# A change to a kernel

A Trainium2 kernel in raw Bass. Each change is traced through the code before it is run; then its result is given, and at the end why.

## The inputs

From the reference program:

~~~python
kernel_name = 'mk_conv_attn_hybrid_d4_conv_nhwc128_c0e06e'
~~~

The reference program's inputs, by name, type and shape:

~~~text
x: float32 [4, 64, 64, 128]
L0_conv_w_qkv: float32 [128, 384]
L0_conv_b_qkv: float32 [384]
L0_conv_w_dw: float32 [384, 1, 3, 3]
L0_conv_b_dw: float32 [384]
L0_conv_pconv_off_w: float32 [4, 32, 32, 3, 3]
L0_conv_w_off: float32 [4, 18, 128]
L0_conv_b_off: float32 [4, 18]
L0_conv_pconv_mask_w: float32 [32, 32, 3, 3]
L0_conv_w_mask: float32 [9, 128]
L0_conv_b_mask: float32 [9]
L0_conv_w_proj: float32 [128, 128]
L0_conv_b_proj: float32 [128]
L1_conv_w_qkv: float32 [128, 384]
L1_conv_w_out: float32 [128, 128]
L1_conv_b_out: float32 [128]
L1_conv_ln_scale: float32 [128]
L2_attn_Wq: float32 [128, 128]
L2_attn_bq: float32 [128]
L2_attn_Wk: float32 [128, 128]
L2_attn_bk: float32 [128]
L2_attn_Wv: float32 [128, 128]
L2_attn_bv: float32 [128]
L2_ffn_gate_w: float32 [64, 128]
L2_ffn_gate_b: float32 [64]
L2_ffn_weight1: float32 [64, 129, 512]
L2_ffn_weight2: float32 [64, 513, 128]
L3_attn_W: float32 [384, 128]
L3_attn_b: float32 [384]
L3_ffn_sigma: float32 [16]
L3_ffn_phi: float32 [4096, 16]
L3_ffn_M_u: float32 [4, 3, 128, 128]
L3_ffn_M_phi_plus: float32 [4, 16, 128, 128]
L3_ffn_M_phi_minus: float32 [4, 16, 128, 128]
L3_ffn_log_weights: float32 [4]
L3_ffn_gumbel: float32 [4]
~~~

## The kernel

This version passes the check below. Parts that the changes do not touch are left out, as marked.

~~~python
from contextlib import ExitStack
import numpy as np
import concourse.bass as bass
from concourse import mybir
F32 = mybir.dt.float32
F32R = mybir.dt.float32r
U32 = mybir.dt.uint32
I32 = mybir.dt.int32
ALU = mybir.AluOpType
ACT = mybir.ActivationFunctionType
AX = mybir.AxisListType.X
P = 128
BATCH, H, W, C = 4, 64, 64, 128
N = H * W
NT = N // P
# ... lines 16 to 21 left out
NG = N // 512
# ... lines 23 to 25 left out
SIZES = 4
FILTERS, LAGS = 16, 3
CH = 64
FREQ = 64
def bcast(row, n):
    return row.unsqueeze(0).broadcast_to([n, row.shape[0]])
class Stage:
    passed = None
    def __init__(self, nc, ctx, name):
        self.nc, self.ctx, self.name, self.sems = nc, ctx, name, []
        ctx.callback(self.close)
    def close(self):
        if self.sems:
            self.nc.all_engine_barrier()
            self.nc.clear_and_free_semaphores(self.sems)
            self.nc.all_engine_barrier()
    def gates(self):
        if Stage.passed is None or Stage.passed[0] is not self.nc:
            Stage.passed = (self.nc, self.nc.alloc_semaphore("passed"))
        return [Stage.passed[1]] * 5
    def sb(self, name, shape, dt=F32):
        return self.ctx.enter_context(self.nc.sbuf_tensor(f"{self.name}_{name}", shape, dt))
    def psum(self, name, shape):
        return self.ctx.enter_context(self.nc.psum_tensor(f"{self.name}_{name}", shape, F32))
    def sem(self, name):
        self.sems.append(self.nc.alloc_semaphore(f"{self.name}_{name}"))
        return self.sems[-1]
class Chain:
    def __init__(self, eng, sem, gate, base=0):
        self.eng, self.sem, self.gate, self.base, self.n = eng, sem, gate, base, 0
    def __call__(self, instruction):
        self.n += 1
        instruction.then_inc(self.sem, 1)
        hold(self.eng, self.sem, self.base + self.n, self.gate)
# ... lines 60 to 83 left out
def first_layers(nc, A, x, x_chan, records, meta, mid, mid_chan, out):
    AHEAD = 4
    RING, HT = 4, GT // 2
# ... lines 87 to 89 left out
    with ExitStack() as ctx:
        st = Stage(nc, ctx, "l01")
# ... lines 92 to 115 left out
        bq_s = st.sb("bq", [P, 3])
# ... lines 117 to 137 left out
        total = st.sb("total", [P, GROUPS])
# ... lines 139 to 155 left out
        ps_s = st.psum("pss", [P, 512])
# ... lines 157 to 179 left out
        s_const = st.sem("const")
# ... lines 181 to 215 left out
        s_exp = st.sem("exp")
# ... lines 217 to 219 left out
        s_dve = st.sem("dve")
# ... lines 221 to 285 left out
        def after(jobs, kind, at=NG - 1):
# ... lines 287 to 305 left out
        block = ctx.enter_context(nc.Block())
# ... lines 307 to 310 left out
        def shift(eng, pieces, sem=a_shift):
# ... lines 312 to 398 left out
            for dst, src in ((id_s, A["ident"]), (cx_s, A["cx"]), (base_s, A["base"]), (cy_s, A["cy"]), (ct_s, A["ctile"])):
# ... lines 400 to 742 left out
        def _(dve):
# ... lines 744 to 1028 left out
            next(side)
# ... lines 1030 to 1041 stand in the diff
        wq_s = st.sb("wq", [P, C])
        wk_s = st.sb("wk", [P, C])
        wv_s = st.sb("wv", [P, C])
# ... lines 1045 to 1060 left out
        peak = st.sb("peak", [P, 1])
        total = st.sb("total", [P, 1])
# ... lines 1063 to 1068 left out
        ps_s = st.psum("pss", [P, 512])
# ... lines 1070 to 1075 stand in the diff
        s_var = st.sem("var")
        s_std = st.sem("std")
        s_one = st.sem("one")
        s_two = st.sem("two")
# ... lines 1080 to 1082 left out
        s_peak = st.sem("peak")
        s_exp = st.sem("exp")
        s_pick = st.sem("pick")
        s_pool = st.sem("pool")
        s_rows = st.sem("rows")
        s_fixed = st.sem("fixed")
# ... lines 1089 to 1096 left out
        s_pooled = st.sem("pooled")
        s_dve = st.sem("dve")
# ... lines 1099 to 1110 left out
        AT = {(kind, b, g): n for n, (kind, b, g, _) in enumerate(jobs)}
        def taken(n, who):
            return sum(j[3] == who for j in jobs[:n + 1])
        ROUND = {key: i + 1 for i, key in enumerate((("one", 0), ("one", 1), ("two", 0), ("one", 2), ("two", 1), ("one", 3), ("two", 2), ("two", 3)))}
        block = ctx.enter_context(nc.Block())
        def tiles(dram, b):
# ... lines 1117 to 1122 stand in the diff
                sp.dma_start(b3_s[:, i:i + 1], src).then_inc(s_const, 16)
            for i, src in enumerate((bk, bv)):
# ... lines 1125 to 1133 stand in the diff
            pe.wait_ge(s_const, 10 * 16)
            for n, (kind, b, g, _) in enumerate(jobs):
# ... lines 1136 to 1139 left out
                if g == 0:
# ... lines 1141 to 1148 left out
                    if kind == "pt":
# ... lines 1150 to 1158 stand in the diff
                    for t in range(4):
                        i = 4 * g + t
                        last = pe.matmul(bank[:, t * P:t * P + P], chan[b % 2][:, i * P:i * P + P], wkv[:, :], start=True, stop=True)
# ... lines 1162 to 1169 left out
                if kind == "gram":
# ... lines 1171 to 1178 left out
                    pe.matmul(ps_s[:, P:2 * P], rep[:, :], id_s[:, :], start=True, stop=True).then_inc(s_scaled, 1)
                if kind == "pt" and g == NG - 1:
                    pe.wait_ge(s_act, taken(n, "act"))
                    if b:
# ... lines 1183 to 1194 stand in the diff
            def exponent(pair):
# ... lines 1196 to 1201 stand in the diff
                if g == 0 and kind == "u2":
                    root(ROUND["two", b])
                if g == 0 and kind == "log" and b < 2:
# ... lines 1205 to 1237 left out
        def _(pool):
            pool.memset(ones[:, :], 1.0).then_inc(s_fixed, 1)
            pool.wait_ge(s_const, 10 * 16)
            pool.wait_ge(s_rows, 32)
            step = Chain(pool, s_pl, s_gate[1])
            step(pool.tensor_tensor(both[:, :], b3_s[:, 1:2], b3_s[:, 2:3], ALU.mult))
            pool.tensor_scalar(both[:, :], both[:, :], float(N), None, ALU.mult).then_inc(s_fixed, 1)
            step(pool.tensor_tensor(rows[:, 0, :], rows[:, 0, :], wv_s[:, :], ALU.mult))
            step(pool.tensor_tensor(rows[:, 1, :], rows[:, 1, :], wk_s[:, :], ALU.mult))
            step(pool.tensor_tensor(cross[:, :], rows[:, 0, :], rows[:, 1, :], ALU.add))
            for b in range(BATCH):
                pool.wait_ge(s_gram, b + 1)
                step(pool.tensor_scalar(prod[:, :], cross[:, :], gram[:, C:C + 1], None, ALU.mult))
                pool.wait_ge(s_halfc, b + 1)
                step(pool.tensor_tensor(half[:, :], half[:, :], wv_s[:, :], ALU.mult))
                step(pool.tensor_tensor(prod[:, :], prod[:, :], half[:, :], ALU.add))
                pool.sem_inc(s_prod, 1)
                pool.wait_ge(s_kv, b + 1)
                step(pool.tensor_scalar(diag[:, :], id_s[:, :], kv[:, :], None, ALU.mult))
                step(pool.tensor_tensor(bkv[:, :], kv[:, :], b3_s[:, 0:1], ALU.mult))
                step(pool.tensor_copy(rep[:, :], bkv[:, :].broadcast_to([P, P])))
# ... lines 1259 to 1269 stand in the diff
                    ins = dve.bn_aggr(lmv[:, t, :], lst[:, t, :])
                step(ins)
                step(dve.tensor_scalar(lve[:, :], lmv[:, :, 1], 1e-5, None, ALU.add))
                dve.sem_inc(s_var, 1)
                dve.wait_ge(s_std, ROUND[kind, b])
                inverse_root(dve, step, lrt[:, :], lve[:, :], lsc[:, :])
                if value:
                    dve.wait_ge(ready, value)
                for t in range(NT):
                    ins = dve.tensor_scalar(dst[:, t, 0:C], src[:, t, :], lmv[:, t, 0:1], lrt[:, t:t + 1], ALU.subtract, ALU.mult)
# ... lines 1280 to 1298 stand in the diff
                logit = picks[:, pair, :]
                dve.wait_ge(s_act, taken(AT["log", 2 * pair + 1, NG - 1], "act"))
                step(dve.tensor_reduce(peak[:, :], logit, AX, ALU.max))
                step(dve.tensor_scalar(peak[:, :], peak[:, :], -1.0, None, ALU.mult))
                dve.sem_inc(s_peak, 1)
            def answered(pair):
# ... lines 1305 to 1312 left out
                dve.sem_inc(s_pick, 1)
            def summed(pair):
                dve.wait_ge(s_pool, pair * 2 + 2)
                for h in range(2):
# ... lines 1317 to 1323 stand in the diff
                folded(b)
# ... lines 1325 to 1333 left out
                    summed(0)
# ... lines 1335 to 1347 stand in the diff
        sel = st.sb("sel", [EXPERTS, EXPERTS, 32])
        act_h = [st.sb(f"act_h{i}", [P, HCH, P]) for i in range(2)]
# ... lines 1350 to 1354 left out
        ps_t = [st.psum(f"pst{i}", [P, 512]) for i in range(2)]
        ps_o = [st.psum(f"pso{i}", [P, C]) for i in range(2)]
        ps = ps_h + ps_t
# ... lines 1358 to 1365 stand in the diff
        s_tc = st.sem("tc")
        s_o = st.sem("o")
        s_oc = st.sem("oc")
        s_res = st.sem("res")
        s_job = st.sem("job")
        s_add = st.sem("add")
        s_out = st.sem("out")
        JOBS = NT // 2
        block = ctx.enter_context(nc.Block())
        def tiles(dram, b):
            return dram[b, :, :].rearrange("(t p) c -> p t c", p=P)
        @block.sync
        def _(sp):
# ... lines 1379 to 1407 stand in the diff
            pe.wait_ge(s_pad, 3)
            def hidden(q):
# ... lines 1410 to 1415 left out
                for j in range(4):
                    mm = pe.matmul(ps_h[q % 2][32 * j:32 * j + 32, :], pool_s[:, 4 * q + j, :], w1_s[r][:, j, :],
# ... lines 1418 to 1426 left out
            def answer(q):
# ... lines 1428 to 1434 left out
                for k in range(HCH):
                    for j in range(4):
                        mm = pe.matmul(ps_o[q % 2][32 * j:32 * j + 32, :], act_t[q % 2][:, k, 32 * j:32 * j + 32], w2_s[r][:, j, k, :],
                                       start=False, stop=k == HCH - 1, tile_position=(0, 32 * j))
                mm.then_inc(s_o, 1)
            for q in range(QUADS + 2):
                if q < QUADS:
                    hidden(q)
                if 1 <= q <= QUADS:
                    turn(q - 1)
# ... lines 1445 to 1453 stand in the diff
                        i = 2 * g + t
                        mm = pe.matmul(ps[n % 4][:, t * 2 * C:t * 2 * C + 2 * C], pick[:, pair, i * P:i * P + P],
                                       res[:, 2 * pair:2 * pair + 2, :].rearrange("p b c -> p (b c)"), start=True, stop=True)
                    mm.then_inc(s_job, 1)
        @block.scalar
        def _(act):
            for q in range(QUADS):
                act.wait_ge(s_h, q + 1)
                if q >= 2:
# ... lines 1463 to 1468 stand in the diff
        @block.vector
        def _(dve):
# ... lines 1471 to 1475 left out
            def copy(q):
                dve.wait_ge(s_t, q + 1)
                if q >= 2:
                    dve.wait_ge(s_o, q - 1)
                dve.tensor_copy(act_t[q % 2][:, :, :].rearrange("p k m -> p (k m)"), ps_t[q % 2][:, :]).then_inc(s_tc, 1)
# ... lines 1481 to 1571 stand in the diff
        k_t = st.sb("k_t", [P, NT, C])
# ... lines 1573 to 1581 left out
        fresh = k_t
        unit = k_t
        scr_q = att[:, :, :].rearrange("p t k -> p (t k)")
        scr_k = state[:, :, :].rearrange("p t c -> p (t c)")[:, 0:N]
        part = st.sb("part", [P, 4, C])
# ... lines 1587 to 1592 left out
        bv_s = st.sb("bv", [P, C])
# ... lines 1594 to 1600 left out
        s_const = st.sem("const")
# ... lines 1602 to 1605 left out
        s_x = [st.sem(f"x{i}") for i in range(2)]
        s_job = st.sem("job")
# ... lines 1608 to 1611 left out
        s_one = st.sem("one")
        s_two = st.sem("two")
        s_low = st.sem("low")
        s_exp = st.sem("exp")
        s_elu = st.sem("elu")
        s_res = st.sem("res")
        s_out = st.sem("out")
        s_unitout = st.sem("unitout")
        s_in = [st.sem(f"in{i}") for i in range(2)]
        s_hat = [st.sem(f"hat{i}") for i in range(3)]
        s_dve = st.sem("dve")
# ... lines 1623 to 1638 left out
        AT = {(kind, b, g): n for n, (kind, b, g, _) in enumerate(jobs)}
# ... lines 1640 to 1647 left out
        block = ctx.enter_context(nc.Block())
        def tiles(dram, b):
            at = slice(b, b + 1) if isinstance(b, int) else bass.ds(b, 1)
            return dram[at, :, :].rearrange("o (t p) c -> (o p) t c", p=P)
        HALVES = (slice(0, P // 2), slice(P // 2, P))
        @block.sync
        def _(sp):
            for dst, src in ((id_s, ident), (cs_s, causal), (bqk, b_qk)):
                sp.dma_start(dst[:, :], src).then_inc(s_const, 16)
            sp.dma_start(w_s[:, :, :], w_t.rearrange("c (f d) -> c f d", d=C)).then_inc(s_const, 16)
# ... lines 1658 to 1664 stand in the diff
                    n = 1 + 4 * b + i
                    if n >= 2:
                        sp.wait_ge(s_job, AT["f", (n - 3) // 4, (n - 3) % 4 * 4 + 3] + 1 if n > 2 else AT["phi", 0, 1] + 1)
# ... lines 1668 to 1675 stand in the diff
            for b in range(BATCH):
                sp.wait_ge(s_two, b + 1)
                for r in HALVES:
                    sp.dma_start(tiles(normal, b)[r, :, :], unit[r, :, :]).then_inc(s_unitout, 16)
                sp.wait_ge(s_unitout, b * 32 + 32)
# ... lines 1681 to 1687 stand in the diff
                pieces(b, (2, 3))
            sp.wait_ge(s_out, BATCH * 32)
# ... lines 1690 to 1720 left out
        def _(pe):
            pe.wait_ge(s_const, 5 * 16)
            pe.wait_ge(s_zero, 3)
            for n, (kind, b, g, _) in enumerate(jobs):
# ... lines 1725 to 1781 left out
                if kind == "f":
                    i, c, h = 1 + 4 * b + g // 4, g % 4 // 2, g % 2
                    if g % 4 == 0:
                        pe.wait_ge(s_in[i % 2], 32 * (i // 2) + (48 if i % 2 == 0 else 32))
                    r = slice(CH * h, CH * h + CH)
                    last = pe.matmul(bank[:, :], dx[r, :], xin[i % 2][r, c * 512:c * 512 + 512], start=True, stop=True, tile_position=(CH * h, 0))
# ... lines 1788 to 1794 stand in the diff
            def exponent(b):
                act.wait_ge(s_low, 2 * b + 1)
                act.activation(scr_q, scr_q, ACT.Exp).then_inc(s_exp, 1)
# ... lines 1798 to 1803 stand in the diff
                    if b:
# ... lines 1805 to 1845 left out
        def _(dve):
            for chan in chans:
# ... lines 1848 to 1857 stand in the diff
                if b + 1 < BATCH:
                    dve.wait_ge(s_job, END["u", b + 1] + 1)
                token_norm(dve, step, s_gate[3], toks[b % 2], unit, lst, lmv, lve[:, :], lrt[:, :], lsc[:, :], 1e-5, s_var, s_std, ROUND["two", b])
                dve.sem_inc(s_two, 1)
            def low(kind, b):
                src, scr = (q_c, scr_q) if kind == "q" else (k_c, scr_k)
# ... lines 1864 to 1914 left out
            def begun(b):
                values(b)
                for kind in ("q", "k"):
                    low(kind, b)
# ... lines 1919 to 1924 stand in the diff
# ... lines 1925 to 1932 left out
def spectral_products(nc, x_hat, phi_hat, mats, ident, dft_phi, dft_out, lag_in, y_raw, y_hat):
    with ExitStack() as ctx:
        st = Stage(nc, ctx, "l3p")
# ... lines 1936 to 1944 left out
        to = [st.sb(f"to{i}", [P, P]) for i in range(2)]
# ... lines 1946 to 1955 left out
        s_const = st.sem("const")
        s_mat = st.sem("mat")
        s_turn = st.sem("turn")
# ... lines 1959 to 1961 left out
        s_x = [st.sem(f"x{i}") for i in range(2)]
# ... lines 1963 to 1965 left out
        s_out = [st.sem(f"out{i}") for i in range(2)]
# ... lines 1967 to 1982 left out
        block = ctx.enter_context(nc.Block())
# ... lines 1984 to 2053 left out
        def _(pool):
            gate = s_gate[1]
            pool.memset(own[:, :, :, :], 0.0).then_inc(s_zero, 1)
            pool.wait_ge(s_mat, 2)
            pool.memset(xs[1], 0.0).then_inc(s_zero, 1)
            pool.wait_ge(s_const, CONSTS)
            pool.wait_ge(s_zero, 2)
            def body(t):
                if t.has(2):
                    if t.has(0):
                        hold(pool, s_psi, t.n + 1, gate)
                    f = four[t.side(2)][:, :, :]
                    pool.tensor_copy(f, fil[:, t.row(2), :].broadcast_to([P, 8, FILTERS])).then_inc(s_four, 1)
                    hold(pool, s_four, 2 * t.n + 5, gate)
                    pool.tensor_tensor(f, f, lag[:, :, :], ALU.mult).then_inc(s_four, 1)
            turns(pool, body)
        @block.tensor
        def _(pe):
# ... lines 2072 to 2138 left out
            PIECES = {0: range(0, 3), 2: range(3, 7), 4: range(7, 10), 5: range(10, 12), 6: range(12, 14), 7: range(14, 16)}
# ... lines 2140 to 2232 left out
def spectral_return(nc, y_hat, dft_y, chunk_mask, resid, out):
    with ExitStack() as ctx:
        st = Stage(nc, ctx, "l3r")
        PIECES = 4
        JOBS = BATCH // 2 * PIECES
        RING = 6
        COLS = CH * C // PIECES
        NX = COLS // 512
        yin = [[st.sb(f"yin{i}_{h}", [P, COLS]) for h in range(2)] for i in range(RING)]
        tok = [st.sb(f"tok{i}", [P, COLS]) for i in range(RING)]
        dy = st.sb("dy", [P, CH])
        ps = [st.psum(f"ps{i}", [P, 512]) for i in range(8)]
        s_const = st.sem("const")
        s_in = [st.sem(f"in{i}") for i in range(RING)]
        s_job = st.sem("job")
        s_add = st.sem("add")
        s_out = [st.sem(f"out{i}") for i in range(RING)]
        block = ctx.enter_context(nc.Block())
# ... lines 2251 to 2256 left out
        def _(sp):
            sp.dma_start(dy[:, :], dft_y).then_inc(s_const, 16)
            for n in range(JOBS):
                pair, cols = at(n)
                r = n % RING
                if n >= RING:
                    sp.wait_ge(s_out[r], 16)
                for h in range(2):
                    image = y_hat[2 * pair + h:2 * pair + h + 1, :, :, :, :].rearrange("b a w s d -> (b a w) (s d)")
                    sp.dma_start(yin[r][h][:, :], image[:, cols]).then_inc(s_in[r], 16)
                sp.dma_start(tok[r][:, :], chunks(resid, pair)[:, cols]).then_inc(s_in[r], 16)
        @block.tensor
        def _(pe):
            pe.wait_ge(s_const, 16)
            for n in range(JOBS):
                r = n % RING
                pe.wait_ge(s_in[r], 48 * (n // RING + 1))
                for g in range(NX):
                    m = n * NX + g
                    if m >= 8:
                        pe.wait_ge(s_add, m - 7)
                    for h in range(2):
                        mm = pe.matmul(ps[m % 8][CH * h:CH * h + CH, :], dy[:, :], yin[r][h][:, g * 512:g * 512 + 512], start=True, stop=True)
                    mm.then_inc(s_job, 1)
        @block.vector
        def _(dve):
            for m in range(JOBS * NX):
                dve.wait_ge(s_job, m + 1)
                t = tok[m // NX % RING][:, m % NX * 512:m % NX * 512 + 512]
                dve.scalar_tensor_tensor(t, ps[m % 8][:, :], chunk_mask[:, :], t, ALU.mult, ALU.add).then_inc(s_add, 1)
        @block.scalar
        def _(act):
            for n in range(JOBS):
                pair, cols = at(n)
                act.wait_ge(s_add, (n + 1) * NX)
                act.dma_start(chunks(out, pair)[:, cols], tok[n % RING][:, :]).then_inc(s_out[n % RING], 16)
            for r in range(RING):
                act.wait_ge(s_out[r], 16 * (1 + int(r + RING < JOBS)))
def host_constants():
    p = np.arange(P)
    ident = np.eye(P, dtype=np.float32)
# ... lines 2298 to 2300 left out
    by = ((k // 3 - 1)[None, :] * dil[:, None]).reshape(-1)
# ... lines 2302 to 2308 left out
    turn = 2 * np.pi * np.outer(c65, w) / (2 * FREQ)
    cos, sin, alt = np.cos(turn), np.sin(turn), (-1.0) ** c65
    zero, one = np.zeros(CH + 1), np.ones(CH + 1)
# ... lines 2312 to 2315 left out
    dft_x = np.concatenate([item0(cos, one), item0(-sin, alt)], 1)[:CH]
# ... lines 2317 to 2320 left out
    turn = 2 * np.pi * ((f[:, None, :] * s[None, :, None]) % (2 * N)) / (2 * N)
    co, si, none = np.cos(turn), np.sin(turn), np.zeros((FREQ, CH, CH))
# ... lines 2323 to 2335 left out
    causal = p[:, None] <= p[None, :]
    tile_in = np.broadcast_to(np.arange(NT)[None, :] < (NT >> np.arange(SIZES))[:, None], (P, SIZES, NT))
    chunk_in = p[:, None] % CH < (CH >> np.arange(SIZES))[None, :]
# ... lines 2339 to 2358 left out
def l2_arrays(i):
    a = {n: np.asarray(i["L2_" + n]) for n in ("attn_Wq", "attn_bq", "attn_Wk", "attn_bk", "attn_Wv", "attn_bv", "ffn_gate_w",
                                               "ffn_gate_b", "ffn_weight1", "ffn_weight2")}
    return dict(
        l2_wq_t=a["attn_Wq"].T, l2_wk=a["attn_Wk"], l2_wv=a["attn_Wv"], l2_bq=a["attn_bq"].reshape(C, 1),
# ... lines 2364 to 2378 stand in the diff
    return dict(
        l3_w_t=a["attn_W"].T, l3_b_qk=a["attn_b"][:2 * C].reshape(2, C).T, l3_b_v=a["attn_b"][2 * C:].reshape(1, C),
# ... lines 2381 to 2387 stand in the diff
    x_hat = nc.dram_tensor("l3_x_hat", (BATCH, 2, FREQ, CH, C), F32).ap()
    y_raw = nc.dram_tensor("l3_y_raw", (FREQ, 4, P, C), F32).ap()
    y_hat = nc.dram_tensor("l3_y_hat", (BATCH, 2, FREQ, CH, C), F32).ap()
    with ExitStack() as ctx:
        st = Stage(nc, ctx, "l3")
        mats = st.sb("mats", [P, 2, FILTERS, C])
        wgt = st.sb("wgt", [P, SIZES])
        sg = st.sb("sg", [P, FILTERS])
# ... lines 2396 to 2413 stand in the diff
    arrays = dict(x=np.asarray(inputs["x"]).reshape(BATCH, N, C), **l0_arrays(inputs), **l1_arrays(inputs), **l2_arrays(inputs),
# ... lines 2415 to 2417 left out
    A = {n: nc.dram_tensor(n, a.shape, mybir.dt.from_np(a.dtype), kind="ExternalInput").ap() for n, a in arrays.items()}
# ... lines 2419 to 2422 left out
~~~

## The check

Each version is built for the chip and then run in the instruction-level simulator with its race detector on. The run must end, and the outputs must be finite and agree with the reference within bounds. A version can fail by a data race, a semaphore race, a deadlock, NaN or inf, wrong values, a read of memory that it has not written, or a refusal by the build. The simulator fills memory that was never written with NaN and refuses most reads of bytes that still belong to an earlier tile.

## Change 1, to the kernel above

~~~diff
--- before.py
+++ after.py
@@ -1030,12 +1030,20 @@
             whole(linear(BATCH - 1))
 EXPERTS, HIDDEN = 64, 512
 HCH = HIDDEN // P
-def gate_layer(nc, x, wq_t, wk, wv, bq, bk, bv, gate_t, gate_b, ident, toks, picks, pooled):
+def quad_load(sp, q, w1, w2, ring, s_w1, s_w2, begun=None):
+    r = q % len(ring)
+    w1_s = ring[r][:, 0:4 * HIDDEN].rearrange("p (e h) -> p e h", h=HIDDEN)
+    w2_s = ring[r][:, 4 * HIDDEN:8 * HIDDEN].rearrange("p (e i) -> p e i", e=4)
+    sp.dma_start(w1_s, w1[4 * q:4 * q + 4, 0:C, :].rearrange("e d h -> d e h")).then_inc(s_w1[r], 16)
+    if begun is not None:
+        sp.wait_ge(*begun)
+    sp.dma_start(w2_s, w2[4 * q:4 * q + 4, 0:HIDDEN, :].rearrange("e (p k) o -> p e (k o)", k=HCH)).then_inc(s_w2[r], 16)
+def gate_layer(nc, x, wq_t, wk, wv, bq, bk, bv, gate_t, gate_b, ident, toks, picks, pooled, ring, w1, w2, s_w1, s_w2):
     with ExitStack() as ctx:
         st = Stage(nc, ctx, "l2a")
         fresh = st.sb("fresh", [P, NT, C + 1])
-        unit = st.sb("unit", [P, 3, NT, C])
-        chan = [st.sb(f"chan{i}", [P, N]) for i in range(2)]
+        unit = [st.sb("unit", [P, NT, C])] + [ring[i][:, :].rearrange("p (t c) -> p t c", c=C) for i in (2, 3)]
+        chan = ring[0:2]
         rest = fresh[:, :, :].rearrange("p t c -> p (t c)")[:, 0:N]
         UNIT = (0, 1, 2, 0)
         id_s = st.sb("id", [P, P])
@@ -1070,6 +1078,7 @@
         ps_t = st.psum("pst", [P, 512])
         s_const = st.sem("const")
         s_x = [st.sem(f"x{b}") for b in range(BATCH)]
+        s_begin = [st.sem(f"begin{i}") for i in range(4)]
         s_job = st.sem("job")
         s_act = st.sem("act")
         s_v = st.sem("v")
@@ -1117,6 +1126,11 @@
             return dram[bass.ds(b, 1), :, :].rearrange("o (t p) c -> (o p) t c", p=P)
         @block.sync
         def _(sp):
+            def tokens(b, t0, t1, landed):
+                for r in (slice(0, P // 2), slice(P // 2, P)):
+                    sp.dma_start(toks[b // 2][r, b % 2, t0:t1, :], tiles(x, b)[r, t0:t1, :]).then_inc(landed, 16)
+            for part in range(4):
+                tokens(0, part * NT // 4, part * NT // 4 + NT // 4, s_begin[part])
             for dst, src in ((id_s, ident), (wq_s, wq_t), (wk_s, wk), (wv_s, wv), (gw_s, gate_t)):
                 sp.dma_start(dst[:, :], src).then_inc(s_const, 16)
             for i, src in enumerate((bq, bk, bv)):
@@ -1125,9 +1139,14 @@
                 sp.dma_start(rows[:, i, :], src.rearrange("d o -> o d").broadcast_to([P, C])).then_inc(s_rows, 16)
             for h in range(2):
                 sp.dma_start(gb_s[EXPERTS * h:EXPERTS * h + EXPERTS, :], gate_b).then_inc(s_const, 16)
-            for b in range(BATCH):
-                for r in (slice(0, P // 2), slice(P // 2, P)):
-                    sp.dma_start(toks[r, b, :, :], tiles(x, b)[r, :, :]).then_inc(s_x[b], 16)
+            for b in range(1, BATCH):
+                tokens(b, 0, NT, s_x[b])
+            sp.wait_ge(s_job, AT["log", 2, NG - 1] + 1)
+            quad_load(sp, 0, w1, w2, ring, s_w1, s_w2)
+            sp.wait_ge(s_job, AT["log", 3, NG - 1] + 1)
+            quad_load(sp, 1, w1, w2, ring, s_w1, s_w2)
+            sp.wait_ge(s_pool, 2)
+            quad_load(sp, 2, w1, w2, ring, s_w1, s_w2)
             sp.wait_ge(s_pooled, BATCH)
         @block.tensor
         def _(pe):
@@ -1150,9 +1169,10 @@
                         pe.wait_ge(s_pick, b + 1)
                 if kind in ("u", "u2"):
                     for t in range(4):
-                        src = fresh[:, 4 * g + t, 0:C] if kind == "u" else unit[:, UNIT[b], 4 * g + t, :]
+                        src = fresh[:, 4 * g + t, 0:C] if kind == "u" else unit[UNIT[b]][:, 4 * g + t, :]
                         last = pe.transpose(bank[:, t * P:t * P + P], src, id_s[:, :])
                 if kind == "gram":
+                    pe.wait_ge(s_fixed, 3)
                     for t in range(NT):
                         last = pe.matmul(bank[:, 0:C + 1], fresh[:, t, 0:C], fresh[:, t, :], start=t == 0, stop=t == NT - 1)
                 if kind == "o":
@@ -1183,12 +1203,11 @@
                         pe.wait_ge(s_pooled, 2)
                     for h in range(2):
                         for t in range(NT):
-                            mm = pe.matmul(ps_t[:, 64 * h:64 * h + 64], unit[:, UNIT[2 * b + h], t, :], rest[:, t * P + 64 * h:t * P + 64 * h + 64],
+                            mm = pe.matmul(ps_t[:, 64 * h:64 * h + 64], unit[UNIT[2 * b + h]][:, t, :], rest[:, t * P + 64 * h:t * P + 64 * h + 64],
                                            start=t == 0, stop=t == NT - 1)
                         mm.then_inc(s_pool, 1)
         @block.scalar
         def _(act):
-            act.wait_ge(s_const, 10 * 16)
             def root(k):
                 act.wait_ge(s_var, k)
                 act.activation(lrt[:, :], lve[:, :], ACT.Sqrt).then_inc(s_std, 1)
@@ -1196,6 +1215,7 @@
                 act.wait_ge(s_peak, pair + 1)
                 act.activation(picks[:, pair, :], picks[:, pair, :], ACT.Exp, bias=peak[:, :], accum_out=total[:, :]).then_inc(s_exp, 1)
             root(1)
+            act.wait_ge(s_const, 10 * 16)
             for n, (kind, b, g, who) in enumerate(jobs):
                 if who != "act":
                     continue
@@ -1259,11 +1279,12 @@
                 pool.sem_inc(s_diag, 1)
         @block.vector
         def _(dve):
-            dve.wait_ge(s_const, 10 * 16)
             step = Chain(dve, s_dve, s_gate[3])
             def normal(b, dst, kind, ready, value, done):
-                src = toks[:, b, :, :]
+                src = toks[b // 2][:, b % 2, :, :]
                 for t in range(NT):
+                    if kind == "one" and b == 0 and t % 8 == 0:
+                        dve.wait_ge(s_begin[t // 8], 32)
                     ins = dve.bn_stats(lst[:, t, :], src[:, t, :])
                 step(ins)
                 for t in range(NT):
@@ -1280,19 +1301,20 @@
                 step(ins)
                 dve.sem_inc(done, 1)
             def one(b):
-                dve.wait_ge(s_x[b], 32)
+                if b:
+                    dve.wait_ge(s_x[b], 32)
                 normal(b, fresh, "one", s_job, AT["gram", b - 1, 0] + 1 if b else 0, s_one)
             def two(b):
-                normal(b, unit[:, UNIT[b], :, :], "two", s_pool, 2 if b == 3 else 0, s_two)
+                normal(b, unit[UNIT[b]], "two", s_pool, 2 if b == 3 else 0, s_two)
             def folded(b):
                 dve.wait_ge(s_wkv, b + 1)
-                step(dve.tensor_tensor(toks[:, b, :, :], toks[:, b, :, :], ps_s[:, P:2 * P].unsqueeze(1).broadcast_to([P, NT, C]), ALU.add))
+                step(dve.tensor_tensor(toks[b // 2][:, b % 2, :, :], toks[b // 2][:, b % 2, :, :], ps_s[:, P:2 * P].unsqueeze(1).broadcast_to([P, NT, C]), ALU.add))
                 dve.sem_inc(s_folded, 1)
             def added(b):
                 for g in range(NG):
                     n = AT["o", b, g]
                     dve.wait_ge(s_job, n + 1)
-                    t4 = toks[:, b, 4 * g:4 * g + 4, :].rearrange("p t c -> p (t c)")
+                    t4 = toks[b // 2][:, b % 2, 4 * g:4 * g + 4, :].rearrange("p t c -> p (t c)")
                     step(dve.tensor_tensor(t4, t4, ps[n % NB][:, :], ALU.add))
                     dve.sem_inc(s_v, 1)
             def chosen(pair):
@@ -1317,7 +1339,6 @@
                     step(dve.tensor_copy(pooled[:, 2 * pair + h, :], ps_t[:, 64 * h:64 * h + 64]))
                     dve.sem_inc(s_pooled, 1)
             dve.memset(fresh[:, :, C], 1.0).then_inc(s_fixed, 1)
-            dve.wait_ge(s_fixed, 3)
             one(0)
             one(1)
             for b in range(BATCH):
@@ -1335,13 +1356,32 @@
             chosen(1)
             answered(1)
             summed(1)
-def expert_layer(nc, toks, pick, pooled, w1, b1, w2, b2, ident, out):
+def expert_layer(nc, toks, pick, pooled, ring, w1, b1, w2, b2, s_w1, s_w2, ident, out, pick_in, picked):
     with ExitStack() as ctx:
         st = Stage(nc, ctx, "l2b")
         QUADS = EXPERTS // 4
-        RING = 4
-        w1_s = [st.sb(f"w1{i}", [P, 4, HIDDEN]) for i in range(RING)]
-        w2_s = [st.sb(f"w2{i}", [P, 4, HCH, C]) for i in range(RING)]
+        RING = len(ring)
+        w1_s = [r[:, 0:4 * HIDDEN].rearrange("p (e h) -> p e h", h=HIDDEN) for r in ring]
+        w2_s = [r[:, 4 * HIDDEN:8 * HIDDEN].rearrange("p (e k o) -> p e k o", e=4, k=HCH) for r in ring]
+        log_weights, gumbel, sigma, m_u, tile_in, chunk_in = pick_in
+        wgt, sg, mats_u, tile_mask, chunk_mask = picked
+        z = st.sb("z", [P, SIZES])
+        gu = st.sb("gu", [P, SIZES])
+        soft = st.sb("soft", [P, SIZES])
+        hard = st.sb("hard", [P, SIZES])
+        none = st.sb("none", [P, 1])
+        peak = st.sb("peak", [P, 1])
+        total = st.sb("total", [P, 1])
+        mu = st.sb("mu", [P, SIZES, LAGS, C])
+        tin = st.sb("tin", [P, SIZES, NT])
+        cin = st.sb("cin", [P, SIZES])
+        s_in = st.sem("in")
+        s_mat = [st.sem(f"mat{i}") for i in range(SIZES)]
+        s_z = st.sem("z")
+        s_exp = st.sem("exp")
+        s_root = st.sem("root")
+        s_dve = st.sem("dve")
+        gate = st.gates()[3]
         b1_s = st.sb("b1", [EXPERTS, HIDDEN])
         b2_s = st.sb("b2", [EXPERTS, C])
         pool_s = st.sb("pool", [P, EXPERTS, 32])
@@ -1358,8 +1398,6 @@
         s_const = st.sem("const")
         s_zero = st.sem("zero")
         s_pad = st.sem("pad")
-        s_w1 = [st.sem(f"w1{i}") for i in range(RING)]
-        s_w2 = [st.sem(f"w2{i}") for i in range(RING)]
         s_h = st.sem("h")
         s_gelu = st.sem("gelu")
         s_t = st.sem("t")
@@ -1379,29 +1417,28 @@
             sp.dma_start(id_s[:, :], ident).then_inc(s_const, 16)
             sp.dma_start(b1_s[:, :], b1).then_inc(s_const, 16)
             sp.dma_start(b2_s[:, :], b2).then_inc(s_const, 16)
-            for q in range(QUADS):
-                r = q % RING
-                if q >= RING:
-                    sp.wait_ge(s_h, q - RING + 1)
-                sp.dma_start(w1_s[r][:, :, :], w1[4 * q:4 * q + 4, 0:C, :].rearrange("e d h -> d e h")).then_inc(s_w1[r], 16)
-                if q >= RING:
-                    sp.wait_ge(s_o, q - RING + 1)
-                sp.dma_start(w2_s[r][:, :, :, :].rearrange("p e k o -> p e (k o)"),
-                             w2[4 * q:4 * q + 4, 0:HIDDEN, :].rearrange("e (p k) o -> p e (k o)", k=HCH)).then_inc(s_w2[r], 16)
-            for b in range(BATCH):
+            quad_load(sp, 3, w1, w2, ring, s_w1, s_w2)
+            for dst, src in ((z, bcast(log_weights, P)), (gu, bcast(gumbel, P)), (sg, bcast(sigma, P)), (cin, chunk_in)):
+                sp.dma_start(dst[:, :], src).then_inc(s_in, 16)
+            sp.dma_start(tin[:, :, :], tile_in).then_inc(s_in, 16)
+            for i in range(SIZES):
+                sp.dma_start(mu[:, i, :, :], m_u[i].rearrange("k d e -> d k e")).then_inc(s_mat[i], 16)
+            for q in range(RING, QUADS):
+                sp.wait_ge(s_h, q - RING + 1)
+                quad_load(sp, q, w1, w2, ring, s_w1, s_w2, (s_o, q - RING + 1))
+            for b in (2, 3, 0, 1):
                 if b % 2 == 0:
                     sp.wait_ge(s_oc, QUADS)
                     sp.wait_ge(s_zero, 1)
                 for j in range(4):
                     r = EXPERTS * (b % 2) + j
                     sp.dma_start(res[r:r + EXPERTS - 3:4, b, :], res_q[32 * j + b:32 * j + b + 1, :, :]).then_inc(s_res, 16)
-            for pair in range(BATCH // 2):
-                for part in range(4):
-                    sp.wait_ge(s_add, pair * JOBS + (part + 1) * JOBS // 4)
-                    t = slice(part * NT // 4, part * NT // 4 + NT // 4)
-                    for h in range(2):
-                        sp.dma_start(tiles(out, 2 * pair + h)[:, t, :], toks[:, 2 * pair + h, t, :]).then_inc(s_out, 16)
-            sp.wait_ge(s_out, 16 * 4 * BATCH)
+            for part in range(4):
+                sp.wait_ge(s_add, (part + 1) * JOBS // 4)
+                t = slice(part * NT // 4, part * NT // 4 + NT // 4)
+                for h in range(2):
+                    sp.dma_start(tiles(out, 2 + h)[:, t, :], toks[1][:, h, t, :]).then_inc(s_out, 16)
+            sp.wait_ge(s_out, 16 * 4 * 2)
         @block.tensor
         def _(pe):
             pe.wait_ge(s_const, 48)
@@ -1445,9 +1482,8 @@
                 if q >= 2:
                     answer(q - 2)
             pe.wait_ge(s_res, 16 * 4 * BATCH)
-            for pair in range(BATCH // 2):
-                for g in range(JOBS):
-                    n = pair * JOBS + g
+            for n in range(2 * JOBS):
+                    pair, g = 1 - n // JOBS, n % JOBS
                     if n >= 4:
                         pe.wait_ge(s_add, n - 3)
                     for t in range(2):
@@ -1463,6 +1499,11 @@
                     act.wait_ge(s_t, q - 1)
                 act.activation(act_h[q % 2][:, :, :].rearrange("p k m -> p m k"), ps_h[q % 2][:, :].rearrange("p (m k) -> p m k", k=HCH),
                                ACT.Gelu).then_inc(s_gelu, 1)
+            act.wait_ge(s_z, 1)
+            act.activation(soft[:, :], z[:, :], ACT.Exp, bias=peak[:, :], accum_out=total[:, :]).then_inc(s_exp, 1)
+            for turn in range(2):
+                act.activation(sg[:, :], sg[:, :], ACT.Sqrt).then_inc(s_root, 1)
+                act.wait_ge(s_root, turn + 1)
         @block.gpsimd
         def _(pool):
             pool.memset(res[:, :, :], 0.0).then_inc(s_zero, 1)
@@ -1481,91 +1522,52 @@
             def keep(q):
                 dve.wait_ge(s_o, q + 1)
                 dve.tensor_copy(res_q[:, q, :], ps_o[q % 2][:, :]).then_inc(s_oc, 1)
+            def choose():
+                step = Chain(dve, s_dve, gate)
+                dve.wait_ge(s_in, 5 * 16)
+                step(dve.tensor_tensor(z[:, :], z[:, :], gu[:, :], ALU.add))
+                step(dve.tensor_reduce(peak[:, :], z[:, :], AX, ALU.max))
+                step(dve.tensor_scalar(peak[:, :], peak[:, :], -1.0, None, ALU.mult))
+                dve.sem_inc(s_z, 1)
+                dve.wait_ge(s_exp, 1)
+                step(dve.reciprocal(total[:, :], total[:, :]))
+                step(dve.tensor_scalar(soft[:, :], soft[:, :], total[:, :], None, ALU.mult))
+                step(dve.tensor_reduce(peak[:, :], soft[:, :], AX, ALU.max))
+                step(dve.tensor_scalar(hard[:, :], soft[:, :], peak[:, :], None, ALU.is_ge))
+                step(dve.memset(none[:, :], 1.0))
+                for i in range(SIZES):
+                    step(dve.tensor_tensor(hard[:, i:i + 1], hard[:, i:i + 1], none[:, :], ALU.mult))
+                    step(dve.tensor_tensor(none[:, :], none[:, :], hard[:, i:i + 1], ALU.subtract))
+                step(dve.tensor_tensor(wgt[:, :], hard[:, :], soft[:, :], ALU.subtract))
+                step(dve.tensor_tensor(wgt[:, :], wgt[:, :], soft[:, :], ALU.add))
+                step(dve.tensor_scalar(tile_mask[:, :], tin[:, 0, :], hard[:, 0:1], None, ALU.mult))
+                step(dve.tensor_scalar(chunk_mask[:, :], cin[:, 0:1], hard[:, 0:1], None, ALU.mult))
+                for i in range(1, SIZES):
+                    step(dve.scalar_tensor_tensor(tile_mask[:, :], tin[:, i, :], hard[:, i:i + 1], tile_mask[:, :], ALU.mult, ALU.add))
+                    step(dve.scalar_tensor_tensor(chunk_mask[:, :], cin[:, i:i + 1], hard[:, i:i + 1], chunk_mask[:, :], ALU.mult, ALU.add))
+                for i in range(SIZES):
+                    dve.wait_ge(s_mat[i], 16)
+                    if i == 0:
+                        step(dve.tensor_scalar(mats_u[:, :, :], mu[:, 0, :, :], wgt[:, 0:1], None, ALU.mult))
+                    else:
+                        step(dve.scalar_tensor_tensor(mats_u[:, :, :], mu[:, i, :, :], wgt[:, i:i + 1], mats_u[:, :, :], ALU.mult, ALU.add))
+                dve.wait_ge(s_root, 2)
             for q in range(QUADS + 1):
                 if q < QUADS:
                     copy(q)
                 if q >= 1:
                     keep(q - 1)
-            for pair in range(BATCH // 2):
-                for g in range(JOBS):
-                    n = pair * JOBS + g
+            choose()
+            for n in range(2 * JOBS):
+                    pair, g = 1 - n // JOBS, n % JOBS
                     dve.wait_ge(s_job, n + 1)
-                    sums = toks[:, 2 * pair:2 * pair + 2, 2 * g:2 * g + 2, :]
+                    sums = toks[pair][:, :, 2 * g:2 * g + 2, :]
                     dve.tensor_tensor(sums, sums, ps[n % 4][:, :].rearrange("p (t b c) -> p b t c", t=2, b=2), ALU.add).then_inc(s_add, 1)
-def choose_candidate(nc, log_weights, gumbel, sigma, m_u, tile_in, chunk_in, wgt, sg, mats_u, tile_mask, chunk_mask):
-    with ExitStack() as ctx:
-        st = Stage(nc, ctx, "l3c")
-        z = st.sb("z", [P, SIZES])
-        gu = st.sb("gu", [P, SIZES])
-        soft = st.sb("soft", [P, SIZES])
-        hard = st.sb("hard", [P, SIZES])
-        none = st.sb("none", [P, 1])
-        peak = st.sb("peak", [P, 1])
-        total = st.sb("total", [P, 1])
-        mu = st.sb("mu", [P, SIZES, LAGS, C])
-        tin = st.sb("tin", [P, SIZES, NT])
-        cin = st.sb("cin", [P, SIZES])
-        s_in = st.sem("in")
-        s_mat = [st.sem(f"mat{i}") for i in range(SIZES)]
-        s_z = st.sem("z")
-        s_exp = st.sem("exp")
-        s_root = st.sem("root")
-        s_dve = st.sem("dve")
-        s_end = st.sem("end")
-        gate = st.gates()[0]
-        block = ctx.enter_context(nc.Block())
-        @block.sync
-        def _(sp):
-            for dst, src in ((z, bcast(log_weights, P)), (gu, bcast(gumbel, P)), (sg, bcast(sigma, P)), (cin, chunk_in)):
-                sp.dma_start(dst[:, :], src).then_inc(s_in, 16)
-            sp.dma_start(tin[:, :, :], tile_in).then_inc(s_in, 16)
-            for i in range(SIZES):
-                sp.dma_start(mu[:, i, :, :], m_u[i].rearrange("k d e -> d k e")).then_inc(s_mat[i], 16)
-            sp.wait_ge(s_end, 1)
-        @block.scalar
-        def _(act):
-            act.wait_ge(s_z, 1)
-            act.activation(soft[:, :], z[:, :], ACT.Exp, bias=peak[:, :], accum_out=total[:, :]).then_inc(s_exp, 1)
-            for _ in range(2):
-                act.activation(sg[:, :], sg[:, :], ACT.Sqrt).then_inc(s_root, 1)
-                act.wait_ge(s_root, _ + 1)
-        @block.vector
-        def _(dve):
-            step = Chain(dve, s_dve, gate)
-            dve.wait_ge(s_in, 5 * 16)
-            step(dve.tensor_tensor(z[:, :], z[:, :], gu[:, :], ALU.add))
-            step(dve.tensor_reduce(peak[:, :], z[:, :], AX, ALU.max))
-            step(dve.tensor_scalar(peak[:, :], peak[:, :], -1.0, None, ALU.mult))
-            dve.sem_inc(s_z, 1)
-            dve.wait_ge(s_exp, 1)
-            step(dve.reciprocal(total[:, :], total[:, :]))
-            step(dve.tensor_scalar(soft[:, :], soft[:, :], total[:, :], None, ALU.mult))
-            step(dve.tensor_reduce(peak[:, :], soft[:, :], AX, ALU.max))
-            step(dve.tensor_scalar(hard[:, :], soft[:, :], peak[:, :], None, ALU.is_ge))
-            step(dve.memset(none[:, :], 1.0))
-            for i in range(SIZES):
-                step(dve.tensor_tensor(hard[:, i:i + 1], hard[:, i:i + 1], none[:, :], ALU.mult))
-                step(dve.tensor_tensor(none[:, :], none[:, :], hard[:, i:i + 1], ALU.subtract))
-            step(dve.tensor_tensor(wgt[:, :], hard[:, :], soft[:, :], ALU.subtract))
-            step(dve.tensor_tensor(wgt[:, :], wgt[:, :], soft[:, :], ALU.add))
-            step(dve.tensor_scalar(tile_mask[:, :], tin[:, 0, :], hard[:, 0:1], None, ALU.mult))
-            step(dve.tensor_scalar(chunk_mask[:, :], cin[:, 0:1], hard[:, 0:1], None, ALU.mult))
-            for i in range(1, SIZES):
-                step(dve.scalar_tensor_tensor(tile_mask[:, :], tin[:, i, :], hard[:, i:i + 1], tile_mask[:, :], ALU.mult, ALU.add))
-                step(dve.scalar_tensor_tensor(chunk_mask[:, :], cin[:, i:i + 1], hard[:, i:i + 1], chunk_mask[:, :], ALU.mult, ALU.add))
-            for i in range(SIZES):
-                dve.wait_ge(s_mat[i], 16)
-                if i == 0:
-                    step(dve.tensor_scalar(mats_u[:, :, :], mu[:, 0, :, :], wgt[:, 0:1], None, ALU.mult))
-                else:
-                    step(dve.scalar_tensor_tensor(mats_u[:, :, :], mu[:, i, :, :], wgt[:, i:i + 1], mats_u[:, :, :], ALU.mult, ALU.add))
-            dve.wait_ge(s_root, 2)
-            dve.sem_inc(s_end, 1)
-def causal_attention_layer(nc, x, w_t, b_qk, b_v, causal, ident, tile_mask, mats_u, m_plus, m_minus, wgt, sg, mats, resid, normal, phi, dft_x, phi_hat, x_hat):
+def causal_attention_layer(nc, x, tokens, w_t, b_qk, b_v, causal, ident, tile_mask, mats_u, m_plus, m_minus, wgt, sg, mats, resid, normal, phi, dft_x, phi_hat, x_hat):
     V1 = C + 1
     with ExitStack() as ctx:
         st = Stage(nc, ctx, "l3a")
-        toks = [st.sb(f"tok{i}", [P, NT, C]) for i in range(2)]
+        toks = [tokens[:, i, :, :] for i in range(2)]
         chans = [st.sb(f"chan{i}", [P, 2 + N]) for i in range(2)]
         q_c = st.sb("q_c", [P, N])
         k_c = st.sb("k_c", [P, N])
@@ -1658,7 +1660,7 @@
             sp.dma_start(bv_s[:, :], b_v.broadcast_to([P, C])).then_inc(s_const, 16)
             def load(b):
                 for r in HALVES:
-                    sp.dma_start(toks[b % 2][r, :, :], tiles(x, b)[r, :, :]).then_inc(s_x[b % 2], 16)
+                    sp.dma_start(tokens[r, b % 2, :, :], tiles(x, b)[r, :, :]).then_inc(s_x[b % 2], 16)
             def pieces(b, two):
                 image = normal[b, :, :].rearrange("(c s) d -> c (s d)", s=CH)
                 for i in two:
@@ -1668,8 +1670,6 @@
                     for h in range(2):
                         at = HALF * h + PIECE * i
                         sp.dma_start(xin[n % 2][CH * h:CH * h + CH, :], image[:, at:at + PIECE]).then_inc(s_in[n % 2], 16)
-            load(0)
-            load(1)
             for h in range(2):
                 sp.dma_start(dx[CH * h:CH * h + CH, :], dft_x).then_inc(s_in[0], 16)
             sp.dma_start(xin[0][0:CH, :], phi).then_inc(s_in[0], 16)
@@ -1681,7 +1681,7 @@
                 pieces(b, (0, 1))
                 sp.wait_ge(s_res, b + 1)
                 for r in HALVES:
-                    sp.dma_start(tiles(resid, b)[r, :, :], toks[b % 2][r, :, :]).then_inc(s_out, 16)
+                    sp.dma_start(tiles(resid, b)[r, :, :], tokens[r, b % 2, :, :]).then_inc(s_out, 16)
                 if b + 2 < BATCH:
                     sp.wait_ge(s_out, b * 32 + 32)
                     load(b + 2)
@@ -1788,7 +1788,6 @@
                 last.then_inc(s_job, 1)
         @block.scalar
         def _(act):
-            act.wait_ge(s_const, 5 * 16)
             def root(kind, b):
                 act.wait_ge(s_var, ROUND[kind, b])
                 act.activation(lrt[:, :], lve[:, :], ACT.Sqrt).then_inc(s_std, 1)
@@ -1798,6 +1797,7 @@
                 act.wait_ge(s_low, 2 * b + 2)
                 act.activation(scr_k, scr_k, ACT.Exp).then_inc(s_exp, 1)
             root("one", 0)
+            act.wait_ge(s_const, 5 * 16)
             for n, (kind, b, g, who) in enumerate(jobs):
                 if g == 0 and kind == "kt":
                     exponent(b)
@@ -1848,10 +1848,10 @@
                 dve.memset(chan[:, 0:2], 0.0).then_inc(s_zero, 1)
             dve.memset(v_t[:, :, C], 1.0).then_inc(s_zero, 1)
             dve.wait_ge(s_zero, 3)
-            dve.wait_ge(s_const, 5 * 16)
             step = Chain(dve, s_dve, s_gate[3])
             def one(b):
-                dve.wait_ge(s_x[b % 2], 32 * (b // 2 + 1))
+                if b >= 2:
+                    dve.wait_ge(s_x[b % 2], 32 * (b // 2))
                 token_norm(dve, step, s_gate[3], toks[b % 2], fresh, lst, lmv, lve[:, :], lrt[:, :], lsc[:, :], 1e-5, s_var, s_std, ROUND["one", b])
                 dve.sem_inc(s_one, 1)
             def two(b):
@@ -1919,6 +1919,7 @@
                 for kind in ("q", "k"):
                     joined(kind, b)
             one(0)
+            dve.wait_ge(s_const, 5 * 16)
             begun(0)
             for b in range(BATCH):
                 masked(b)
@@ -2364,15 +2365,19 @@
         l2_bk=a["attn_bk"].reshape(C, 1), l2_bv=a["attn_bv"].reshape(C, 1), l2_gate_t=a["ffn_gate_w"].T,
         l2_gate_b=a["ffn_gate_b"].reshape(-1, 1), l2_w1=a["ffn_weight1"], l2_w2=a["ffn_weight2"],
         l2_b1=a["ffn_weight1"][:, C, :], l2_b2=a["ffn_weight2"][:, HIDDEN, :])
-def layer2(nc, x, out, A):
+def layer2(nc, x, out, A, tokens, mats, picked):
     with ExitStack() as ctx:
         st = Stage(nc, ctx, "l2")
         pooled = st.sb("pooled", [P, BATCH, EXPERTS])
-        toks = st.sb("toks", [P, BATCH, NT, C])
+        toks = [tokens, st.sb("toks", [P, 2, NT, C])]
         picks = st.sb("picks", [P, BATCH // 2, N])
+        ring = [st.sb(f"ring{i}", [P, N]) for i in range(3)] + [mats[:, :, :, :].rearrange("p s k c -> p (s k c)")]
+        s_w1 = [st.sem(f"w1{i}") for i in range(len(ring))]
+        s_w2 = [st.sem(f"w2{i}") for i in range(len(ring))]
         gate_layer(nc, x, A["l2_wq_t"], A["l2_wk"], A["l2_wv"], A["l2_bq"], A["l2_bk"], A["l2_bv"], A["l2_gate_t"], A["l2_gate_b"],
-                   A["ident"], toks, picks, pooled)
-        expert_layer(nc, toks, picks, pooled, A["l2_w1"], A["l2_b1"], A["l2_w2"], A["l2_b2"], A["ident"], out)
+                   A["ident"], toks, picks, pooled, ring, A["l2_w1"], A["l2_w2"], s_w1, s_w2)
+        expert_layer(nc, toks, picks, pooled, ring, A["l2_w1"], A["l2_b1"], A["l2_w2"], A["l2_b2"], s_w1, s_w2, A["ident"], out,
+                     (A["l3_log_weights"], A["l3_gumbel"], A["l3_sigma"], A["l3_m_u"], A["tile_in"], A["chunk_in"]), picked)
 def l3_arrays(i):
     a = {n: np.asarray(i["L3_" + n]) for n in ("attn_W", "attn_b", "ffn_sigma", "ffn_phi", "ffn_M_u", "ffn_M_phi_plus", "ffn_M_phi_minus",
                                                "ffn_log_weights", "ffn_gumbel")}
@@ -2381,7 +2386,7 @@
         l3_sigma=a["ffn_sigma"], l3_phi=a["ffn_phi"].reshape(CH, CH * FILTERS),
         l3_m_u=a["ffn_M_u"], l3_m_plus=a["ffn_M_phi_plus"], l3_m_minus=a["ffn_M_phi_minus"],
         l3_log_weights=a["ffn_log_weights"], l3_gumbel=a["ffn_gumbel"])
-def layer3(nc, x, out, A):
+def layers23(nc, x2, x3, out, A):
     resid = nc.dram_tensor("l3_resid", (BATCH, N, C), F32).ap()
     normal = nc.dram_tensor("l3_normal", (BATCH, N, C), F32).ap()
     phi_hat = nc.dram_tensor("l3_phi_hat", (2, FREQ, CH, FILTERS), F32).ap()
@@ -2396,18 +2401,18 @@
         mats_u = st.sb("mats_u", [P, LAGS, C])
         tile_mask = st.sb("tile_mask", [P, NT])
         chunk_mask = st.sb("chunk_mask", [P, 1])
-        choose_candidate(nc, A["l3_log_weights"], A["l3_gumbel"], A["l3_sigma"], A["l3_m_u"],
-                         A["tile_in"], A["chunk_in"], wgt, sg, mats_u, tile_mask, chunk_mask)
-        causal_attention_layer(nc, x, A["l3_w_t"], A["l3_b_qk"], A["l3_b_v"], A["causal"], A["ident"], tile_mask,
-                               mats_u, A["l3_m_plus"], A["l3_m_minus"], wgt, sg, mats, resid, normal, A["l3_phi"], A["dft_x"], phi_hat.rearrange("a w s k -> (a w) (s k)"),
-                               x_hat.rearrange("b a w s d -> b (a w) (s d)"))
+        with ExitStack() as inner:
+            tokens = Stage(nc, inner, "l23").sb("tokens", [P, 2, NT, C])
+            layer2(nc, x2, x3, A, tokens, mats, (wgt, sg, mats_u, tile_mask, chunk_mask))
+            causal_attention_layer(nc, x3, tokens, A["l3_w_t"], A["l3_b_qk"], A["l3_b_v"], A["causal"], A["ident"], tile_mask,
+                                   mats_u, A["l3_m_plus"], A["l3_m_minus"], wgt, sg, mats, resid, normal, A["l3_phi"], A["dft_x"], phi_hat.rearrange("a w s k -> (a w) (s k)"),
+                                   x_hat.rearrange("b a w s d -> b (a w) (s d)"))
         spectral_products(nc, x_hat, phi_hat, mats, A["ident"], A["dft_phi"], A["dft_out"], A["lag_in"], y_raw, y_hat)
         spectral_return(nc, y_hat, A["dft_y"], chunk_mask, resid, out)
 def build(nc, A, out):
     x1, x2, x3 = (nc.dram_tensor(f"x{i}", (BATCH, N, C), F32).ap() for i in (1, 2, 3))
     layers01(nc, A["x"], x1, x2, A)
-    layer2(nc, x2, x3, A)
-    layer3(nc, x3, out, A)
+    layers23(nc, x2, x3, out, A)
 def kernel(**inputs):
     import concourse.bacc as bacc
     from concourse.bass_utils import run_bass_kernel_spmd
~~~

### Trace

Step 1, inventory in diff order.
- New `quad_load`: w1 to columns 0:2048 of `ring[r]`, w2 to 2048:4096, on `s_w1[r]`, `s_w2[r]`.
- `gate_layer`: `chan = ring[0:2]`; `unit` is one own buffer plus `ring[2]`, `ring[3]`; new `s_begin`; token load of batch 0 in four parts; three quad loads; `s_const` and `s_fixed` waits moved; toks index becomes `toks[b // 2][:, b % 2]`.
- `expert_layer`: weights as ring views, candidate choice absorbed (z, gu, mu, tin, ...), pair order 1 then 0, only batches 2 and 3 stored.
- `choose_candidate` removed.
- Attention: `toks` are views of `tokens`; `load(0)`, `load(1)` gone; `s_x` thresholds shifted; const waits moved.
- `layer2`, `layers23`, `build`: allocation and nesting.

Step 2, shapes. `ring[i]` is [P, 4096]. `mats` is 2*16*128 = 4096 columns, so its flat view matches. w1 takes 4*512 = 2048, w2 takes 4*4*128 = 2048. `unit[UNIT[b]]` is either [P, NT, C] or a view with t = 32, c = 128; `dst[:, t, 0:C]` works on both.

Step 3, early token loads. Part p fills tiles 8p to 8p+7 by two DMAs, 32 on `s_begin[p]`. DVE waits at t = 0, 8, 16, 24 with `dve.wait_ge(s_begin[t // 8], 32)`. For t = 31 the wait of t = 24 holds. Batches 1 to 3 wait `s_x[b]` 32 in `one`. Only one target per semaphore is used, and it is its total.

Step 4, moved const waits. May DVE read a constant early? `one(0)` and `one(1)` read toks and the norm buffers. Its later work waits on PE jobs or on ACT results that follow PE and pool, and both begin with `wait_ge(s_const, 10 * 16)`. ACT's `root(1)` reads only `lve`; the wait follows before jobs. The DVE loop lines that are left out cannot be checked.

Step 5, `s_fixed`. Increments: pool ones, pool `both`, DVE memset of `fresh[:, :, C]`, total 3. PE waits 3 before gram, the reader of `fresh[:, t, :]` with the ones column. Kind "u" reads only 0:C. `one(0)` writes 0:C, disjoint from the memset. Pool's increments depend on `s_const` and `s_rows`, not on PE, so no cycle forms.

Step 6, ring reuse in the gate layer. Is `chan[0]` still in use when quad 0 lands? Batches 0 and 2 use it; the wait is `AT["log", 2, NG - 1] + 1`. Batch 3 uses `chan[1]`, freed by log 3. The printed matmuls read `chan[b % 2]`; the log matmul is left out, but log follows u2 of its batch. `ring[2]` is `unit[1]`, batch 1 only, last read by the pooling matmuls of pair 0, h = 1; `s_pool` reaches 2 exactly there. `ring[3]` holds batch 2 and is read for pair 1, h = 0; quad 3 is issued only in `expert_layer`, after the closing barrier. `two(3)` writes `unit[0]` after `s_pool` 2. Each reuse follows the last reader.

Step 7, do the loads survive the stage end? Their semaphores belong to `layer2`'s stage, as does the ring, and `mats` is further out. The l2a close does not clear them. Nothing in l2a depends on SP's three loads, so SP waiting for log 3 before `s_pool` 2 only delays.

Step 8, expert weights. q = 3 loads at once. q = 4 waits `s_h` 1, loads w1, waits `s_o` 1, loads w2: the former gates. q = 15 waits 12 and 12. `s_w1[r]` gets 16 per quad, four times, as before.

Step 9, space in expert_layer, bytes per partition. pooled 1024, two toks 65536, picks 32768, three rings 49152, mats 16384: 164864. wgt 16, sg 64, mats_u 1536, tile_mask 128, chunk_mask 4: 166612. mu 6144, tin 512, z, gu, soft, hard, cin 80, three scalars 12: 173360. b1 2048, b2 512, pool 8192, sel 8192, act_h 4096: 196400. From use, act_t 4096, res_q 8192, res 2048, id 512 in the lines left out: 211248. The Trainium skill's SBUF page gives about 208 KiB usable, 212992. Slack is about 1.7 KiB, enough for rounding of a few small tensors. In the gate layer, old large buffers 64+32+48+32+16.5+1 KiB equal the new 32+32+32+48+16+16+16.5+1 KiB; growth is 1748 bytes. The total there cannot be formed.

Step 10, candidate choice. `s_in` counts five DMAs, 80 = `5 * 16`. DVE then makes z and peak, each held, and raises `s_z`. ACT reads z after `s_z` 1, and `sg` is covered because `s_z` follows the `s_in` wait. The second Sqrt follows `s_root` 1; DVE waits 2. mu slices wait `s_mat[i]` 16. ACT reaches `s_z` after 16 Gelu calls, DVE after 16 keeps, which need those Gelus: no cycle.

Step 11, reversed pairs. n = 0 gives pair 1, g 0; n = 15 pair 1, g 15; n = 16 pair 0, g 0; n = 31 pair 0, g 15. PE and DVE use the same formula. SP waits `s_add` 4, 8, 12, 16, the tiles of pair 1, and stores `toks[1]`; `s_out` is 4*2*16 = 128. `s_res` is 16 DMAs, 256. Bank n % 4 is reused after `s_add` n-3.

Step 12, end of the expert block. Nobody waits for `s_add` 32 now: PE stops at 28, SP at 16. Are the last four adds into `tokens` loose, or do their increments race with the clear? `Stage.close` runs `all_engine_barrier()` before the clear, and this barrier is a drain plus wait on every engine. The Trainium skill's PSUM page says that a drain waits for the engine to go fully idle. The adds are engine instructions with attached increments, so both data and increments precede the clear and attention's first read.

Step 13, attention. `tokens` holds batches 0 and 1 after their adds. `one(0)` and `one(1)` need no load. `load(2)` raises `s_x[0]` to 32, and `one(2)` waits 32 * (2 // 2) = 32; the same for batch 3 on `s_x[1]`. Only batches 2 and 3 of x3 are loaded, and those were stored with the wait of 128. `load(b + 2)` still follows the resid store's wait. The dx and phi counts on `s_in[0]` stay 48. DVE waits for the constants before `begun(0)`, ACT before its jobs.

Step 14, weighing. No printed line yields a certain fault. The riskiest new access is attention's read of `tokens[:, 0:2]` left in SBUF by adds that no semaphore wait covers; the drain in `self.nc.all_engine_barrier()` closes it. Next are the 1.7 KiB of space slack and the readers in left out lines. The forecast is a pass.

Verdict before the run: it passes the check (chance of passing: 80 in 100).

### Result

The version passed the check. It also gave the right result on a Trainium2 chip.

## Why change 1 passed

A near version failed with a semaphore race:

~~~text
SemaphoreRace: DVE (I-15937) waits for semaphore $109 l2a_x0 >= 32, which can be met by SP (I-14586) (incremented it to 16), SP (I-14587) (incremented it to 32) and also by SP (I-14591) (incremented it to 96), SP (I-14592) (incremented it to 112): on hardware the wait may pass after either.
~~~

From that version to this one:

~~~diff
--- before.py
+++ after.py
@@ -1079,4 +1079,5 @@
         s_const = st.sem("const")
         s_x = [st.sem(f"x{b}") for b in range(BATCH)]
+        s_begin = [st.sem(f"begin{i}") for i in range(4)]
         s_job = st.sem("job")
         s_act = st.sem("act")
@@ -1126,9 +1127,9 @@
         @block.sync
         def _(sp):
-            def tokens(b, t0, t1):
+            def tokens(b, t0, t1, landed):
                 for r in (slice(0, P // 2), slice(P // 2, P)):
-                    sp.dma_start(toks[b // 2][r, b % 2, t0:t1, :], tiles(x, b)[r, t0:t1, :]).then_inc(s_x[b], 16)
+                    sp.dma_start(toks[b // 2][r, b % 2, t0:t1, :], tiles(x, b)[r, t0:t1, :]).then_inc(landed, 16)
             for part in range(4):
-                tokens(0, part * NT // 4, part * NT // 4 + NT // 4)
+                tokens(0, part * NT // 4, part * NT // 4 + NT // 4, s_begin[part])
             for dst, src in ((id_s, ident), (wq_s, wq_t), (wk_s, wk), (wv_s, wv), (gw_s, gate_t)):
                 sp.dma_start(dst[:, :], src).then_inc(s_const, 16)
@@ -1140,5 +1141,5 @@
                 sp.dma_start(gb_s[EXPERTS * h:EXPERTS * h + EXPERTS, :], gate_b).then_inc(s_const, 16)
             for b in range(1, BATCH):
-                tokens(b, 0, NT)
+                tokens(b, 0, NT, s_x[b])
             sp.wait_ge(s_job, AT["log", 2, NG - 1] + 1)
             quad_load(sp, 0, w1, w2, ring, s_w1, s_w2)
@@ -1284,5 +1285,5 @@
                 for t in range(NT):
                     if kind == "one" and b == 0 and t % 8 == 0:
-                        dve.wait_ge(s_x[0], 32 * (t // 8 + 1))
+                        dve.wait_ge(s_begin[t // 8], 32)
                     ins = dve.bn_stats(lst[:, t, :], src[:, t, :])
                 step(ins)
~~~

Batch 0 now arrives in four parts of two DMAs each, and DVE begins `bn_stats` part by part. This is where it could most easily have broken. In the near version all eight DMAs raised `s_x[0]`, with waits at 32, 64, 96 and 128. The message shows `l2a_x0 >= 32` reachable through the first increments, to 16 and 32, and also through later SP increments, to 96 and 112. The eight DMAs are issued with no wait between them, so a later part could fill the count while part 0 is still landing.

The deciding rule is in the message and on the DMA page of the Trainium skill: DMA completion is not FIFO, and DMAs in flight that share a semaphore make a partial count meaningless.

Here `tokens(0, ..., s_begin[part])` gives each part its own semaphore, and `dve.wait_ge(s_begin[t // 8], 32)` asks for the full total of its two DMAs. No other increment can meet it. Batches 1 to 3 keep one target, 32, on their own `s_x[b]`.

The SBUF handover also holds. The last four adds into `tokens` are covered by no printed `s_add` wait, but `all_engine_barrier()` in `Stage.close` stands between them and attention. The simulator and the chip run both passed.

The trace in hindsight. The forecast was right. Step 3 decided it: one semaphore per part, one target, equal to its total.

Step 4 is false in "both begin with `wait_ge(s_const, 10 * 16)`": pool first issues `pool.memset(ones[:, :], 1.0)`. Step 5 is false in "Pool's increments depend on `s_const` and `s_rows`": that memset's increment precedes both waits, and only the `both` increment depends on them. Step 9 is false in "16.5": `fresh` takes 32 * 129 * 4 = 16512 bytes, 16.125 KiB, the same on both sides.

Step 9 guessed the sizes of `act_t`, `res_q`, `res` and `id`; steps 4 and 6 leaned on DVE and log lines left out. Step 12 took the barrier's inner drain from description, as its body is not printed. The pass settles that the space suffices.

To carry over. When one load is split into parts that a consumer takes one by one, check that parts in flight together have separate semaphores, each awaited at its full total, instead of rising thresholds on one.
